# A change to a kernel

A Trainium2 kernel in raw Bass for eight cores. Each change is traced through the code before it is run; then its result is given, and at the end why.

## The inputs

From the reference program:

~~~python
kernel_name = 'mk_seq_postln_d1_jaxref_2048_860b9f'
def setup_inputs(seed: int = 0):
    np.random.seed(seed)
    _w = jnp.asarray
    def _L0_attn_setup():
        import jax, jax.numpy as jnp
        import numpy as np
        D_INNER = 2048
        D_STATE = 16
        DT_RANK = 128
        BATCH = 2
        SEQLEN = 2048
        key = jax.random.key(seed)
        ks = jax.random.split(key, 5)
        x = jax.random.normal(ks[0], (BATCH, SEQLEN, D_INNER), dtype=jnp.float32)
        x_proj_w = jax.random.normal(ks[1], (DT_RANK + 2 * D_STATE, D_INNER), dtype=jnp.float32) * (1.0 / np.sqrt(D_INNER))
        dt_proj_w = jax.random.normal(ks[2], (D_INNER, DT_RANK), dtype=jnp.float32) * (1.0 / np.sqrt(DT_RANK))
        dt_proj_b = jax.random.normal(ks[3], (D_INNER,), dtype=jnp.float32) * 0.1
        a_init = jnp.broadcast_to(jnp.arange(1, D_STATE + 1, dtype=jnp.float32)[None, :], (D_INNER, D_STATE))
        A_log = jnp.log(a_init)
        D_param = jnp.ones((D_INNER,), dtype=jnp.float32)
        return {'x': x, 'x_proj_w': x_proj_w, 'dt_proj_w': dt_proj_w, 'dt_proj_b': dt_proj_b, 'A_log': A_log, 'D_param': D_param}
    _L0_attn_in = _L0_attn_setup()
    def _L0_ffn_setup():
        import jax, jax.numpy as jnp
        import numpy as np
        EPS = 1e-07
        CURVATURE = 1.0
        MAX_NORM_RATIO = 0.99
        B, L, N, K = (4, 2048, 2048, 2048)
        def _ternary_init(key, n, k):
            rand = jax.random.normal(key, (n, k), dtype=jnp.float32)
            threshold = 0.5 * jnp.mean(jnp.abs(rand))
            return jnp.where(rand > threshold, 1.0, jnp.where(rand < -threshold, -1.0, 0.0)).astype(jnp.float32)
        key = jax.random.key(seed)
        kx, kw = jax.random.split(key)
        x = jax.random.normal(kx, (B, L, N), dtype=jnp.float32)
        weight = _ternary_init(kw, N, K)
        scale = jnp.full((K,), 1.0 / np.sqrt(N), dtype=jnp.float32)
        return {'x': x, 'weight': weight, 'scale': scale}
    _L0_ffn_in = _L0_ffn_setup()
    _d = {
        "L0_attn_x": _L0_attn_in["x"],
        "L0_attn_x_proj_w": _L0_attn_in["x_proj_w"],
        "L0_attn_dt_proj_w": _L0_attn_in["dt_proj_w"],
        "L0_attn_dt_proj_b": _L0_attn_in["dt_proj_b"],
        "L0_attn_A_log": _L0_attn_in["A_log"],
        "L0_attn_D_param": _L0_attn_in["D_param"],
        "L0_ffn_weight": _L0_ffn_in["weight"],
        "L0_ffn_scale": _L0_ffn_in["scale"],
    }
    _x0 = _d["L0_attn_x"]
    _d["L0_attn_x"] = jax.random.normal(jax.random.fold_in(jax.random.key(seed), 1), (8, 2048, 2048), dtype=_x0.dtype)
    del _x0
    return _d
~~~

## The kernel

This version passes the check below. Parts that the changes do not touch are left out, as marked.

~~~python
import numpy as np
import ml_dtypes
import concourse.bass as bass
import concourse.mybir as mybir
from concourse.bass_utils import run_bass_kernel_spmd
from contextlib import ExitStack
F32 = mybir.dt.float32
BF16 = mybir.dt.bfloat16
AF = mybir.ActivationFunctionType
ALU = mybir.AluOpType
L = 2048
DM = 2048
NST = 16
TL = 512
NCH = L // TL
NDT = DM // 128
NKT = 16
NTB = TL // 128
NP = NST // 2
STEPS = NDT * NP
NK = NCH * STEPS
NJ = NCH * NDT
# ... lines 23 to 25 left out
RD = 1.0 / DM
SEMS = (
    "const_in", "xpw_in", "dtw_in", "wc0", "wc1", "xq0", "xq1", "xq2",
    "xq3", "bct_in",
    "bc_scr", "ut0", "ut1", "ut2", "rt_in", "et0", "et1", "w0", "w1",
    "out_st", "memsets",
    "crep0", "crep2", "crep4", "crep6", "crep7", "ht0", "ht1", "ht2",
    "yt_mm", "bc_mm", "du_mm", "dpre_mm", "b_mm", "y_mm", "d_mm", "mean_mm",
# ... lines 34 to 46 stand in the diff
LAST = NCH - 1
S_MEAN = 10
S_MROW = 18
S_FFN = 13
S_RT = 13
S_SRR = (48, 52, 56, 60)
# ... lines 53 to 60 stand in the diff
S_BC = 90
S_DU = 106
S_XQ = (20, 30, 44, 74)
# ... lines 64 to 69 left out
P_STEP = 3
NR = 26
NG = 5
# ... lines 73 to 85 stand in the diff
    if tb is None:
        return base + ROWS.index(name) + 1
    return base + len(ROWS) + tb * len(PER_TB) + PER_TB.index(name) + 1
def n_last(name):
    return ROWS_LAST.index(name) + 1
# ... lines 91 to 94 left out
def r2_at(k, after):
    for c in range(LAST):
        for tb in range(NTB):
            if (c + 1) * STEPS + S_R2[tb] + after == k:
                return c, tb
    return None
# ... lines 101 to 104 left out
    return next(st for st in range(STEPS) if ffn_at(st) >= 17 * (kt + 1))
def partial_tiles():
    tiles = []
    for kt in range(NKT):
        st = P_FFN + sum(tiles) // P_STEP
        tiles.append(min((st - 16) // NP + 1, NDT - 2))
    return tiles
PART = partial_tiles()
def part_at(st):
# ... lines 114 to 123 stand in the diff
    return ("u_h", j + 1) if j < 2 else ("u", j - 1)
def gth(k):
    j, p = divmod(k, NP)
    return j * len(GP) + GP.index(p) + 1
class K:
    def build(s):
# ... lines 130 to 142 left out
        s.out_d = dr("out", [L, DM], F32, kind="ExternalOutput").ap()
        s.wbf_d = dr("wbf", [NKT, 128, NDT, 128], BF16, kind="Internal").ap()
        s.bcscr_d = dr("bcscr", [NP, 2 * TL], BF16, kind="Internal").ap()
        with ExitStack() as ctx:
            def sb(name, shape, dt):
                return ctx.enter_context(nc.sbuf_tensor(name, shape, dt))
# ... lines 149 to 156 left out
            s.eye_b = sb("eye_b", [128, 128], BF16)
            s.avg_b = sb("avg_b", [128, 128], BF16)
            s.sel_b = sb("sel_b", [128, 1], BF16)
            s.cw_scl = sb("cw_scl", [128, 1], F32)
            s.state = sb("state", [128, NDT, NST], BF16)
# ... lines 162 to 169 stand in the diff
            s.x_b = sb("x_b", [128, 24, TL], BF16)
            s.du_b = sb("du_b", [128, TL], BF16)
            s.bc32 = sb("bc32", [32, TL], BF16)
            s.bcT = sb("bcT", [128, NTB, 32], BF16)
            s.delta = sb("delta", [128, 3, TL], BF16)
            s.u_b = sb("u_b", [128, 2, TL], BF16)
            s.uT = sb("uT", [128, 3, NTB, 128], BF16)
            s.diagB = sb("diagB", [128, NP, NTB, 2, 128], BF16)
# ... lines 178 to 183 left out
            s.r_b = sb("r_b", [128, NR, TL], BF16)
            s.rT = sb("rT", [128, NTB, DM], BF16)
            s.w_sl = sb("w_sl", [128, 2, NDT, 128], BF16)
            s.e_k = sb("e_k", [128, 2, TL], BF16)
            s.eT = sb("eT", [128, NTB, DM], BF16)
            s.r2_b = sb("r2_b", [128, DM], F32)
            late_a = s.diagB[:].rearrange("p k b n t -> p (k b n t)"
                                          ).bitcast(F32)
# ... lines 192 to 198 stand in the diff
            s.ps_y = pb[:, 0:512]
# ... lines 200 to 206 stand in the diff
            s.sem = {nm: ctx.enter_context(nc.semaphore(nm)) for nm in SEMS}
            block = ctx.enter_context(nc.Block())
            block.sync(s.sync_program)
# ... lines 210 to 216 left out
    def part(s, kt):
        if kt == 15:
            return s.u_b[:].rearrange("p s t -> p (s t)").bitcast(F32)
        if kt in (9, 10):
            f = s.c_xpw[:].rearrange("p d r -> p (d r)").bitcast(F32)
            return f[:, (kt - 9) * TL:(kt - 8) * TL]
        if kt in (12, 13):
            f = s.c_dtw[:].bitcast(F32)
            return f[:, (kt - 12) * TL:(kt - 11) * TL]
        q = s.part_x(kt)
        return s.x_b[:, q:q + 2, :].rearrange("p s t -> p (s t)").bitcast(F32)
# ... lines 228 to 238 stand in the diff
        return s.C_rep[:, kt % NG, kt // NG % 2, :]
    def t(s, name):
        names = ("mean", "srr", "see", "r2sum", "r2sq", "lnq", "rq", "nmr",
                 "nm", "mm", "bq", "m2", "var", "ve", "epse", "lnve", "rs2",
                 "v2r", "v2", "lv", "v", "w", "num", "a", "d", "ld", "rd",
                 "f1", "o", "om", "lo", "ro", "f2", "ff", "srd", "w1",
                 "nm0", "sb", "ffe", "ffs", "mean2", "two", "arg", "c1")
        return s.tok[:, names.index(name), :]
    def sync_program(s, e):
        S = s.sem
# ... lines 249 to 257 left out
        for k in range(NK):
# ... lines 259 to 278 left out
            if c + 1 < NCH and st - (STEPS - 1) in GP:
                s.sync_crep(e, c + 1, st - (STEPS - 1))
            if 1 <= c < NCH and st + 1 in GP:
                s.sync_crep(e, c, st + 1)
            for g in range(NKT):
                if k == S_SUM - 4 + SUM_GAP * g:
# ... lines 285 to 316 stand in the diff
                e.wait_ge(S["e_ev"], n + 1)
                if kt == 0 and c > 0:
                    e.wait_ge(S["sq"], c * NTB)
                e.dma_start_transpose(
                    out=s.eT[:, :, kt * 128:(kt + 1) * 128],
                    in_=s.e_k[:, n % 2, :]
                ).then_inc(S["et1" if n % 2 else "et0"], 16)
    def sync_et_last(s, e, kt):
        S = s.sem
# ... lines 326 to 342 stand in the diff
        S = s.sem
        k = j * NP + TP[w]
# ... lines 345 to 352 left out
        S = s.sem
# ... lines 354 to 365 left out
    def sync_crep(s, e, c, p):
        S = s.sem
        if p == 0:
            e.wait_ge(S["bc_scr"], (c + 1) * 16)
        if c > 0:
            e.wait_ge(S["cmul"], gth(c * STEPS - NP + p))
# ... lines 372 to 375 left out
    def sync_ut(s, e, j):
        S = s.sem
        e.wait_ge(S[tile_u(j)[0]], tile_u(j)[1])
        if j >= 3:
            e.wait_ge(S["b_mm"], (j - 2) * NP)
# ... lines 381 to 387 stand in the diff
            e.wait_ge(S["r2"], c * NTB)
        e.dma_start_transpose(
            out=s.rT[:, :, i * 128:(i + 1) * 128],
            in_=s.r_b[:, (c * NDT + i) % NR, :]).then_inc(S["rt_in"], 16)
    def load_w(s, e, g):
        S = s.sem
# ... lines 394 to 398 left out
        if g >= NCH * NKT + 2:
            e.wait_ge(S["part_mm"], g - NCH * NKT - 1)
        elif g >= 2:
            e.wait_ge(S["ffn_mm"], g - 1)
        e.dma_start(out=s.w_sl[:, g % 2, 0:n, :],
                    in_=s.wbf_d[g % NKT, :, 0:n, :]
# ... lines 405 to 421 stand in the diff
        for q in range(4):
            s.gpsimd_x(e, 0, q)
# ... lines 424 to 428 left out
        for k in range(NK):
# ... lines 430 to 455 left out
            hit = r2_at(k, 5)
            if hit and hit[0] == LAST - 1:
                s.gpsimd_norm(e, hit[1])
# ... lines 459 to 466 stand in the diff
            e.wait_ge(S["d_mm"], (c * 4 + q - 6) * 4 + 4)
        j = c * NDT + q * 4
        xin = s.xT_d.rearrange("(dt p) l -> p dt l", p=128)[
            :, q * 4:q * 4 + 4, c * TL:(c + 1) * TL]
        e.dma_start(out=s.x_b[:, j % 24:j % 24 + 4, :], in_=xin
                    ).then_inc(S["xq%d" % q], 16)
    def tile_u(s, e, j, done):
        S = s.sem
# ... lines 475 to 480 left out
        e.tensor_tensor(s.u_b[:, j % 2, :], s.delta[:, j % 3, :],
                        s.x_slot(j), ALU.mult).then_inc(done, 1)
    def gpsimd_carry(s, e, j):
        S = s.sem
        e.wait_ge(S["a0"], j - NDT + 1)
        e.wait_ge(S["st_ev"], (j - NDT) * 2 + 2)
        if j - NDT >= 3:
            e.wait_ge(S["b_mm"], (j - 2) * NP)
# ... lines 489 to 493 left out
        S = s.sem
# ... lines 495 to 505 left out
    def diag_b(s, e, c, p, done):
        S = s.sem
        e.wait_ge(S["bct_in"], (c + 1) * 16)
        if c > 0:
            e.wait_ge(S["b_mm"], c * STEPS - NP + p + 1)
# ... lines 511 to 517 left out
        S = s.sem
# ... lines 519 to 527 left out
    def token_values(s, e, c, st):
        S = s.sem
        row = S["row"]
        t = s.t
        tt, ts = e.tensor_tensor, e.tensor_scalar
# ... lines 533 to 545 left out
        if st == S_V2:
            e.wait_ge(S["see"], (c + 1) * NTB)
            e.wait_ge(S["arow"], n_arow(c, "rs2"))
            tt(t("v2r"), t("see"), t("rs2"), ALU.mult).then_inc(row, 1)
# ... lines 550 to 552 left out
        if st == S_V2 + 2:
            e.wait_ge(S["arow"], n_arow(c, "w"))
            ts(t("num"), t("w"), -1.0, 1.0, ALU.mult, ALU.add
               ).then_inc(row, 1)
            ts(t("a"), t("v"), EPS_F, None, ALU.add).then_inc(row, 1)
            ts(t("w1"), t("w"), 1.0, None, ALU.add).then_inc(row, 1)
            after("w1")
            tt(t("d"), t("w1"), t("a"), ALU.mult).then_inc(row, 1)
        if st == S_V2 + 4:
            e.wait_ge(S["arow"], n_arow(c, "rd"))
            tt(t("f1"), t("num"), t("rd"), ALU.mult).then_inc(row, 1)
            after("f1")
            tt(t("o"), t("f1"), t("v"), ALU.mult).then_inc(row, 1)
            after("o")
            ts(t("om"), t("o"), EPS_F, None, ALU.max).then_inc(row, 1)
        if st == S_V2 + 6:
            e.wait_ge(S["arow"], n_arow(c, "ro"))
# ... lines 570 to 572 left out
            tt(t("ff"), t("f1"), t("f2"), ALU.mult).then_inc(row, 1)
    def token_mean(s, e, c, tb):
        row = s.sem["row"]
        t = s.t
        tt = e.tensor_tensor
        col = slice(tb, tb + 1)
# ... lines 579 to 581 left out
        e.wait_ge(row, n_row(c, "mm", tb))
        tt(t("bq")[:, col], t("epse")[:, col], t("mm")[:, col],
           ALU.subtract).then_inc(row, 1)
    def gpsimd_r2(s, e, c, tb):
        S = s.sem
        t = s.t
        row = S["row"]
# ... lines 589 to 595 stand in the diff
        e.tensor_scalar(t("nm0")[:, col], t("r2sum")[:, col], -RD, None,
                        ALU.mult).then_inc(row, 1)
        e.wait_ge(row, n_row(c, "nm0", tb))
        e.tensor_tensor(t("nm")[:, col], t("nm0")[:, col],
                        t("mean")[:, col], ALU.subtract).then_inc(row, 1)
        s.token_mean(e, c, tb)
    def gpsimd_norm(s, e, tb):
        S = s.sem
        t = s.t
        col = slice(tb, tb + 1)
        e.wait_ge(S["nmr"], n_a2(LAST - 1, tb))
# ... lines 607 to 627 stand in the diff
        for dt in range(NDT):
            if dt % 4 == 0:
# ... lines 630 to 633 left out
        e.wait_ge(S["du_ev"], 1)
        s.dpre_mm(e, 0, s.ps_f(1))
# ... lines 636 to 642 stand in the diff
            j, p = divmod(k, NP)
            if p == 0 and 2 <= j + 2 < NJ:
                s.tensor_dpre(e, j + 2)
            if 0 <= k + 1 < NK:
# ... lines 647 to 672 left out
    def tensor_dpre(s, e, j):
        S = s.sem
# ... lines 675 to 678 left out
        if dt == 3 and c > 0:
            e.wait_ge(S["mrow_ev"], c)
# ... lines 681 to 686 left out
        S = s.sem
# ... lines 688 to 701 left out
    def tensor_yt(s, e, k):
        S = s.sem
# ... lines 704 to 710 left out
        for tb in range(NTB):
            for n in range(2):
                mm = e.matmul(s.ps_y[:, tb * 128:(tb + 1) * 128],
# ... lines 714 to 717 left out
    def tensor_b(s, e, k):
        S = s.sem
# ... lines 720 to 730 left out
        for tb in range(NTB):
            for n in range(2):
                mm = e.matmul(
# ... lines 734 to 736 left out
            if tb == 0 and c > 0:
                if p == 0:
                    e.wait_ge(S["carry"], j - NDT + 1)
                e.matmul(s.ps_b[:, k % 2, 1, 0:1], s.eye_b[:],
                         s.carry[:, j % 3, p:p + 1], start=False, stop=True,
                         skip_group_check=True)
        mm.then_inc(S["b_mm"], 1)
    def tensor_misc(s, e, k, c, st):
        S = s.sem
# ... lines 746 to 770 left out
    def tensor_ffn(s, e, k, c, st):
        S = s.sem
        if c == 0 and st >= S_SUM and (st - S_SUM) % SUM_GAP == 0:
            g = (st - S_SUM) // SUM_GAP
            if g < NKT:
# ... lines 776 to 778 left out
                for dt in range(NDT):
                    mm = e.matmul(s.ps_f(g)[:, 0:128], s.avg_b[:],
# ... lines 781 to 806 left out
    def mrow_mm(s, e):
        for tb in range(NTB):
            e.matmul(s.ps_m[:, tb:tb + 1],
                     s.mean_b[:, tb * 128:(tb + 1) * 128],
                     s.sel_b[:, 0:1], start=True, stop=True,
                     skip_group_check=True).then_inc(s.sem["mrow_mm"], 1)
    def tensor_part(s, e, st):
        S = s.sem
        for m in range(part_at(st), part_at(st + 1)):
# ... lines 816 to 818 left out
            if i == 0:
                if kt < 2:
                    e.wait_ge(S["e_ev"], LAST * NKT - 1 + kt)
                else:
                    e.wait_ge(S["part_ev"], kt - 1)
                e.wait_ge(S["w1" if g % 2 else "w0"], (g // 2 + 1) * 16)
            if i == PART[kt] - 1:
                e.wait_ge(S["r_ev"], LAST * NDT + i + 1)
            mm = e.matmul(s.ps_f(kt), s.w_sl[:, g % 2, i, :],
                          s.r_b[:, (LAST * NDT + i) % NR, :],
                          start=(i == 0), stop=(i == PART[kt] - 1))
            if i == PART[kt] - 1:
                mm.then_inc(S["part_mm"], 1)
    def tensor_mean_last(s, e, dt):
        S = s.sem
        if dt == 0:
            e.wait_ge(S["sp_exp"], NJ)
        e.wait_ge(S["r_ev"], LAST * NDT + dt + 1)
# ... lines 837 to 839 left out
    def tensor_rest(s, e):
        S = s.sem
# ... lines 842 to 845 left out
        e.wait_ge(S["mean_ev"], NCH)
        s.ffn_mean(e, 0)
        s.ffn_mean(e, 1)
        s.mrow_mm(e)
        e.wait_ge(S["scan"], NK)
# ... lines 851 to 866 stand in the diff
            if kt < 2:
# ... lines 868 to 876 stand in the diff
        e.matmul(s.ps_late(kt), s.cw[:, kt, :], s.mean_b[:], start=False,
                 stop=True).then_inc(s.sem["ffn_mm"], 1)
    def scalar_program(s, e):
        S = s.sem
# ... lines 881 to 888 left out
        s.scalar_sp_exp(e, 0, s.ps_f(1))
        s.scalar_sp_ln(e, 0)
# ... lines 891 to 897 stand in the diff
            c, st = divmod(k, STEPS)
            j, p = divmod(k, NP)
            if k + 2 < NK:
                s.scalar_dae(e, k + 2)
            if p == 1 and j + 2 < NJ:
# ... lines 903 to 919 left out
            if c == 0 and st >= S_SUM + 2 and (st - S_SUM - 2) % SUM_GAP == 0:
                g = (st - S_SUM - 2) // SUM_GAP
                if g < NKT:
                    e.wait_ge(S["ffn_mm"], g + 1)
                    act(s.cw[:, g, :], s.ps_f(g)[:, 0:128], AF.Copy,
                        scale=s.cw_scl[:, 0:1]).then_inc(S["chi_ev"], 1)
# ... lines 926 to 932 left out
    def scalar_last(s, e):
        S = s.sem
        act = e.activation
        t = s.t
        for kt in range(NKT):
            if LAST * STEPS + part_done(kt) >= NK:
                s.scalar_part(e, kt)
# ... lines 940 to 960 stand in the diff
        act(t("lv"), t("v2"), AF.Ln).then_inc(S["arow_l"], 1)
        after("lv")
        act(t("v"), t("lv"), AF.Exp, scale=0.5).then_inc(S["arow_l"], 1)
        after("v")
        act(t("w"), t("v"), AF.Exp, scale=-2.0).then_inc(S["arow_l"], 1)
        e.wait_ge(S["row_t"], n_last("arg"))
        act(t("lnq"), t("arg"), AF.Ln).then_inc(S["arow_l"], 1)
# ... lines 968 to 975 stand in the diff
        if c > 0:
            e.wait_ge(S["bct_in"], c * 16)
# ... lines 978 to 980 left out
        S = s.sem
# ... lines 982 to 989 left out
        S = s.sem
# ... lines 991 to 993 left out
    def scalar_dae(s, e, k):
        S = s.sem
# ... lines 996 to 1001 left out
        e.activation(s.dae_x[:, k % 3, 0, :], s.delta[:, j % 3, :], AF.Exp,
                     scale=s.c_A[:, n:n + 1])
# ... lines 1004 to 1007 left out
        S = s.sem
# ... lines 1009 to 1022 left out
        S = s.sem
# ... lines 1024 to 1029 left out
    def scalar_r(s, e, j):
        S = s.sem
        e.wait_ge(S["d_mm"], j + 1)
        if j >= NR:
            old = (j - NR) // NDT
            e.wait_ge(S["ffn_mm"], (old + 2) * NKT)
            e.wait_ge(S["rt_in"], (old + 1) * NDT * 16)
        e.activation(s.r_b[:, j % NR, :], s.ps_y, AF.Copy
                     ).then_inc(S["r_ev"], 1)
    def scalar_part(s, e, kt):
        S = s.sem
        e.wait_ge(S["part_mm"], kt + 1)
        if kt < 4:
            e.wait_ge(S["d_mm"], LAST * NDT)
        elif kt in (9, 10):
            e.wait_ge(S["du_mm"], NCH * NDT)
            e.wait_ge(S["bc_mm"], NCH * NDT)
        elif kt in (12, 13):
            e.wait_ge(S["dpre_mm"], NJ)
        elif kt == 15:
            e.wait_ge(S["ut%d" % ((NJ - 2) % 3)], ((NJ - 2) // 3 + 1) * 16)
            e.wait_ge(S["ut%d" % ((NJ - 1) % 3)], ((NJ - 1) // 3 + 1) * 16)
        else:
            e.wait_ge(S["d_mm"], LAST * NDT + s.part_x(kt) + 2)
        e.activation(s.part(kt), s.ps_f(kt), AF.Copy,
                     scale=s.c_scl[:, kt:kt + 1]).then_inc(S["part_ev"], 1)
    def scalar_mean(s, e, c):
        S = s.sem
        e.wait_ge(S["mean_mm"], (c + 1) * NDT)
        e.wait_ge(S["ffn_mm"], (c + 1) * NKT)
        e.activation(s.mean_b[:], s.ps_m, AF.Copy).then_inc(S["mhi_ev"], 1)
    def scalar_mrow(s, e, c):
        S = s.sem
        e.wait_ge(S["mrow_mm"], (c + 1) * NTB)
        if c > 0:
            e.wait_ge(S["row"], n_row(c - 1, "var"))
        e.activation(s.t("mean"), s.ps_m[:, 0:NTB], AF.Copy
                     ).then_inc(S["mrow_ev"], 1)
    def scalar_srr(s, e, c, tb):
        S = s.sem
        if tb == 0:
            e.wait_ge(S["rt_in"], (c + 1) * NDT * 16)
            if c > 0:
                e.wait_ge(S["out_st"], c * NTB * 16)
                e.wait_ge(S["row"], n_row(c - 1, "var"))
        else:
            e.wait_ge(S["srr"], c * NTB + tb)
        e.activation(s.r2_b[:], s.rT[:, tb, :], AF.Square,
                     accum_out=s.t("srr")[:, tb:tb + 1]).then_inc(S["srr"], 1)
    def scalar_tokens(s, e, c, st):
        S = s.sem
        act = e.activation
        t = s.t
        def after(name):
            e.wait_ge(S["arow"], n_arow(c, name))
        def after_row(name, tb=None):
# ... lines 1086 to 1090 left out
        for kt in range(NKT):
            if st == kt_done(kt):
                n = c * NKT + kt
                e.wait_ge(S["ffn_mm"], n + NKT + 1)
                if n >= 2:
                    e.wait_ge(S["et1" if n % 2 else "et0"], n // 2 * 16)
                act(s.e_k[:, n % 2, :], s.ps_f(n), AF.Copy,
                    scale=s.c_scl[:, kt:kt + 1]).then_inc(S["e_ev"], 1)
        for tb in range(NTB):
            col = slice(tb, tb + 1)
# ... lines 1101 to 1103 left out
            if st == S_SEE[tb]:
                if tb == 0:
                    e.wait_ge(S["et0"], (c + 1) * NKT // 2 * 16)
                    e.wait_ge(S["et1"], (c + 1) * NKT // 2 * 16)
                    e.wait_ge(S["srr"], (c + 1) * NTB)
                else:
                    e.wait_ge(S["see"], n)
                act(s.r2_b[:], s.eT[:, tb, :], AF.Square,
                    accum_out=t("see")[:, col]).then_inc(S["see"], 1)
        if st == S_VAR + 1:
            after_row("ve")
            act(t("lnve"), t("ve"), AF.Ln).then_inc(S["arow"], 1)
            after("lnve")
            act(t("rs2"), t("lnve"), AF.Exp, scale=-1.0
                ).then_inc(S["arow"], 1)
# ... lines 1119 to 1135 left out
    def scalar_r2(s, e, k):
        S = s.sem
        act = e.activation
        t = s.t
        def after_row(c, name, tb=None):
            e.wait_ge(S["row"], n_row(c, name, tb))
        hit = r2_at(k, 0)
        if hit:
            c, tb = hit
            after_row(c, "ff")
            act(s.eT[:, tb, :], s.eT[:, tb, :], AF.Copy,
                scale=t("ff")[:, tb:tb + 1],
                accum_out=t("r2sum")[:, tb:tb + 1]).then_inc(S["fe"], 1)
        if r2_at(k, 3):
            s.scalar_r2sq(e, *r2_at(k, 3))
        if r2_at(k, 4):
            c, tb = r2_at(k, 4)
            col = slice(tb, tb + 1)
            n = n_a2(c, tb)
            after_row(c, "bq", tb)
            e.wait_ge(S["sq"], n)
            act(t("lnq")[:, col], t("r2sq")[:, col], AF.Ln, scale=RD,
                bias=t("bq")[:, col]).then_inc(S["lnq"], 1)
            e.wait_ge(S["lnq"], n)
            act(t("rq")[:, col], t("lnq")[:, col], AF.Exp, scale=-0.5
                ).then_inc(S["rq"], 1)
            e.wait_ge(S["rq"], n)
            act(t("nmr")[:, col], t("nm")[:, col], AF.Copy,
                scale=t("rq")[:, col]).then_inc(S["nmr"], 1)
        hit = r2_at(k, 5)
        if hit and hit[0] < LAST - 1:
            c, tb = hit
            col = slice(tb, tb + 1)
            e.wait_ge(S["nmr"], n_a2(c, tb))
            act(s.r2_b[:], s.r2_b[:], AF.Identity,
                scale=t("rq")[:, col], bias=t("nmr")[:, col]
                ).then_inc(S["o_ev"], 1)
    def scalar_r2sq(s, e, c, tb):
        S = s.sem
        e.wait_ge(S["r2"], c * NTB + tb + 1)
        e.activation(s.eT[:, tb, :], s.r2_b[:], AF.Square,
                     accum_out=s.t("r2sq")[:, tb:tb + 1]
                     ).then_inc(S["sq"], 1)
    def vector_program(s, e):
# ... lines 1180 to 1188 stand in the diff
            e.memset(s.cw_scl[q:q + 1, :], -float(DM)
                     ).then_inc(S["memsets"], 1)
        e.wait_ge(S["a_exp"], 1)
# ... lines 1192 to 1218 left out
        S = s.sem
# ... lines 1220 to 1223 left out
    def vector_last(s, e):
        S = s.sem
        s.vector_mean(e, NCH)
        for kt in range(NKT):
            e.wait_ge(S["ffn_mm"], NCH * NKT + kt + 1)
            e.wait_ge(S["part_ev"], kt + 1)
            e.scalar_tensor_tensor(
                s.e_last(kt), s.ps_late(kt), s.c_scl[:, kt:kt + 1],
# ... lines 1232 to 1267 stand in the diff
        row = S["row_t"]
        e.wait_ge(S["mrow_ev"], NCH)
        e.tensor_tensor(t("m2"), t("mean"), t("mean"), ALU.mult
                        ).then_inc(row, 1)
        e.wait_ge(S["srr"], NCH * NTB)
        e.tensor_scalar(t("srd"), t("srr"), RD, None, ALU.mult
                        ).then_inc(row, 1)
        e.wait_ge(row, n_last("srd"))
        e.tensor_tensor(t("var"), t("srd"), t("m2"), ALU.subtract
                        ).then_inc(row, 1)
        e.wait_ge(row, n_last("var"))
        e.tensor_scalar(t("ve"), t("var"), EPS_LN, None, ALU.add
                        ).then_inc(row, 1)
        e.wait_ge(row, n_last("ve"))
        e.tensor_scalar(t("epse"), t("ve"), EPS_LN, None, ALU.mult
                        ).then_inc(row, 1)
        e.reciprocal(t("rs2"), t("ve")).then_inc(row, 1)
        e.wait_ge(row, n_last("epse"))
        e.tensor_tensor(t("sb"), t("srd"), t("epse"), ALU.add
                        ).then_inc(row, 1)
    def last_scale(s, e):
        S = s.sem
# ... lines 1290 to 1302 stand in the diff
        ts(t("num"), t("w"), -1.0, 1.0, ALU.mult, ALU.add).then_inc(row, 1)
        ts(t("a"), t("v"), EPS_F, None, ALU.add).then_inc(row, 1)
        e.wait_ge(row, n_last("a"))
        e.scalar_tensor_tensor(t("d"), t("w"), 1.0, t("a"), ALU.add,
                               ALU.mult).then_inc(row, 1)
        e.wait_ge(row, n_last("d"))
        e.reciprocal(t("rd"), t("d")).then_inc(row, 1)
        e.wait_ge(row, n_last("rd"))
        tt(t("f1"), t("num"), t("rd"), ALU.mult).then_inc(row, 1)
        e.wait_ge(row, n_last("f1"))
        tt(t("o"), t("f1"), t("v"), ALU.mult).then_inc(row, 1)
        e.wait_ge(row, n_last("o"))
        ts(t("om"), t("o"), EPS_F, None, ALU.max).then_inc(row, 1)
        e.wait_ge(row, n_last("om"))
        e.reciprocal(t("ro"), t("om")).then_inc(row, 1)
        e.wait_ge(row, n_last("ro"))
        ts(t("f2"), t("ro"), MAXN, 1.0, ALU.mult, ALU.min).then_inc(row, 1)
        e.wait_ge(row, n_last("f2"))
        tt(t("ff"), t("f1"), t("f2"), ALU.mult).then_inc(row, 1)
    def last_norm(s, e):
        S = s.sem
# ... lines 1324 to 1351 stand in the diff
        j, p = divmod(k, NP)
        if p % 4 == 0 and j > 0:
            e.wait_ge(S["st_ev"], min(j - 1, NJ - NDT - 1) * 2 + p // 4 + 1)
        if k >= NP and p in TP:
            e.wait_ge(S["ht%d" % TP.index(p)], j * 16)
# ... lines 1357 to 1359 left out
        e.wait_ge(S["b_mm"], k + 1)
# ... lines 1361 to 1364 left out
        e.tensor_tensor_scan(
# ... lines 1366 to 1368 left out
            init, ALU.mult, ALU.add).then_inc(S["scan"], 1)
# ... lines 1370 to 1405 left out
~~~

## The check

Each version is built for the chip and then run in the instruction-level simulator with its race detector on. The run must end, and the outputs must be finite and agree with the reference within bounds. A version can fail by a data race, a semaphore race, a deadlock, NaN or inf, wrong values, a read of memory that it has not written, or a refusal by the build. The simulator fills memory that was never written with NaN and refuses most reads of bytes that still belong to an earlier tile. The race detector takes semaphore waits and drains, with what follows from them, as order. Queue order serves between TensorE's matmuls and transposes, except in the row-tile case below; on another engine it does not order a compute instruction's write after an earlier compute instruction's read, whatever the distance. It also counts as data races, when nothing orders them, two engines on one PSUM bank and 32-partition quadrant, reads included; two matmuls from different row tiles of one tiling mode into one bank and quadrant; and two Pool instructions in which different Q7 cores both read or both write the same 16 partitions, the cores being counted from each operand's start partition. A wait on an engine's compute instruction covers its earlier compute instructions. Most reads of SBUF or PSUM bytes last written under another tensor's name are refused, padding included.

## Change 1, to the kernel above

~~~diff
--- before.py
+++ after.py
@@ -34,13 +34,13 @@
     "mrow_mm", "ffn_mm",
     "a_exp", "d1_add", "d0", "a0", "carry", "zero_col", "bc_ev", "du_ev", "sp_exp", "sp_ln", "dae", "st_ev",
     "r_ev", "mhi_ev", "mean_ev", "mrow_ev", "chi_ev", "cw_ev", "e_ev", "srr", "see",
-    "arow", "fe", "sq", "lnq", "rq", "se_mm", "sq_l", "arow_l", "t_a", "t_p",
-    "nmr", "o_ev", "o_ev_v", "cr_l",
+    "arow", "fe", "sq", "lnq", "rq", "sq_l", "arow_l",
+    "nmr", "o_ev", "o_ev_l",
     "a_neg", "diag_d", "diag_h", "diag", "diag_c", "scan", "row", "row_t", "r2",
     "cmul", "u_h", "u",
-    "part_mm", "part_ev", "wr0", "wr1", "wp0", "wp1", "wp2", "wp3",
-    "el0", "el1", "el2", "e_ev_v", "o_ev_p",
-)
+    "part_mm", "part_ev", "wr0", "wr1", "st_mm",
+    "et_l", "out_p", "x_l", "s_ev", "e_ev_v", "o_ev_p",
+) + tuple("wl%d" % kt for kt in range(2, 16))
 TP = (1, 3, 5)
 GP = (0, 2, 4, 6, 7)
 NTP = len(TP)
@@ -53,8 +53,7 @@
 S_VAR = 62
 S_SEE = (71, 74, 77, 80)
 S_V2 = 82
-RT_LAST = (120, 121, 121, 123, 123, 125, 125, 127, 127, 127, 127, 127, 128,
-           128, 129, 136)
+RT_LAST = (120, 121, 121, 123, 123, 125, 125)
 S_WR = 100
 S_R2 = (89, 98, 107, 116)
 FFN_STEP = 5
@@ -73,13 +72,11 @@
 ROWS = ("m2", "srd", "var", "ve", "epse", "v2r", "v2", "num", "a", "w1", "d",
         "f1", "o", "om", "f2", "ff")
 PER_TB = ("nm0", "nm", "mm", "bq")
-ROWS_LAST = ("m2", "srd", "var", "ve", "epse", "rs2", "sb", "sums", "v2r",
-             "v2", "num", "a", "d", "rd", "f1", "o", "om", "ro", "f2", "ff",
-             "ffe", "ffs", "mean2", "two", "mm", "q1", "q", "arg", "nmr",
-             "c1")
+ROWS_LAST = ("m2", "srd", "var", "ve", "epse", "rs2", "sb", "v2r", "v2",
+             "num", "a", "d", "rd", "f1", "o", "om", "ro", "f2", "ff", "ffe",
+             "ffs", "mean2", "two", "mm", "q1", "q", "arg", "nmr")
 AROWS_LAST = ("lv", "v", "w", "lnq", "rq")
-PIECES = ((0, 8), (8, 13), (13, 16))
-NPC = len(PIECES)
+ST_LAG = 2
 AROWS = ("lnve", "rs2", "lv", "v", "w", "ld", "rd", "lo", "ro")
 def n_row(c, name, tb=None):
     base = c * (len(ROWS) + NTB * len(PER_TB))
@@ -114,10 +111,8 @@
     return min(max(P_STEP * (st - P_FFN), 0), sum(PART))
 def part_done(kt):
     return P_FFN - (-sum(PART[:kt + 1]) // P_STEP)
-def rest_in(kt):
-    if kt < 2:
-        return "wr%d" % kt, 16
-    return "wp%d" % (kt % 4), (kt + 2) // 4 * 16
+def rest_at(kt):
+    return sum(NDT - PART[q] for q in range(4, kt))
 def mean_last(dt):
     return max(107 + dt, NP * dt + 17)
 def tile_u(j):
@@ -162,8 +157,7 @@
             s.cw = sb("cw", [128, NKT, 128], BF16)
             s.mean_b = sb("mean_b", [128, TL], BF16)
             s.tok = sb("tok", [128, 44, NTB], F32)
-            s.acc = sb("acc", [128, 2, NTB, NPC], F32)
-            s.sums = sb("sums", [128, 2, NTB], F32)
+            s.zero_b = sb("zero_b", [128, 3 * NTB], BF16)
             s.d0_f = sb("d0_f", [128, 1], F32)
             s.a0_f = sb("a0_f", [128, NP], F32)
             s.carry = sb("carry", [128, 3, NP], BF16)
@@ -192,7 +186,7 @@
             late_b = s.h[:].rearrange("p k n t -> p (k n t)").bitcast(F32)
             s.r2_late = (s.r2_b[:], late_a[:, 0:DM], late_a[:, DM:2 * DM],
                          late_b[:, 0:DM])
-            s.junk_late = late_b[:, DM:2 * DM]
+            s.prod = s.h[:, 4:8, :, :].rearrange("p k n t -> p (k n) t")
             pa = ctx.enter_context(nc.psum_tensor("pa", [128, 2048], F32))
             pb = ctx.enter_context(nc.psum_tensor("pb", [128, 2048], F32))
             s.ps_b = pa[:].rearrange("p (k n t) -> p k n t", k=2, n=2)
@@ -200,7 +194,7 @@
             s.ps_late = lambda kt: (
                 pb[:, 512 + kt % 6 * 512:1024 + kt % 6 * 512] if kt % 6 < 2
                 else pa[:, (kt % 6 - 2) * 512:(kt % 6 - 1) * 512])
-            s.ps_se = pb[:, 0:NTB]
+            s.ps_st = pb[:, 0:3 * NTB]
             s.ps_f = lambda g: pb[:, 512 + g % 2 * 512:1024 + g % 2 * 512]
             s.ps_m = pb[:, 1536:2048]
             s.ps_bc = pb[0:32, 1536:2048]
@@ -228,11 +222,26 @@
     def part_x(s, kt):
         return {0: 16, 1: 18, 2: 20, 3: 22, 4: 0, 5: 2, 6: 4, 7: 6, 8: 8,
                 11: 10, 14: 12}[kt]
-    def w_rest(s, kt):
-        if kt % 4 >= 2:
-            return s.w_sl[:, kt % 2, :, :]
-        q = 12 + 4 * (kt % 4)
-        return s.r_b[:, q:q + 4, :].rearrange("p s (d k) -> p (s d) k", k=128)
+    def w_rest(s, kt, dt):
+        if kt >= 4:
+            q = (rest_at(kt) + dt - PART[kt]) * 128
+            return s.diagB[:].rearrange("p k b n t -> p (k b n t)"
+                                        )[:, q:q + 128]
+        if kt >= 2:
+            return s.w_sl[:, kt % 2, dt, :]
+        q = 12 + 4 * kt + dt // 4
+        return s.r_b[:, q, dt % 4 * 128:dt % 4 * 128 + 128]
+    def w_rest_in(s, kt):
+        n = PART[kt]
+        if kt >= 4:
+            q = rest_at(kt) * 128
+            return s.diagB[:].rearrange("p k b n t -> p (k b n t)")[
+                :, q:q + (NDT - n) * 128].rearrange("p (d k) -> p d k", k=128)
+        if kt >= 2:
+            return s.w_sl[:, kt % 2, n:NDT, :]
+        q = 12 + 4 * kt
+        return s.r_b[:, q:q + 4, :].rearrange("p s (d k) -> p (s d) k", k=128
+                                              )[:, n:NDT, :]
     def e_last(s, kt):
         if kt < 2 * NG:
             return s.g[:, kt % NG, kt // NG, :]
@@ -285,32 +294,29 @@
                     s.load_w(e, g)
             if 0 < c < NCH:
                 s.sync_tokens(e, c - 1, st)
-            for i in range(NDT):
-                if k == LAST * STEPS + RT_LAST[i]:
-                    s.sync_rt(e, LAST, i)
+            for i, at in enumerate(RT_LAST):
+                if k == LAST * STEPS + at:
+                    s.transpose_r(e, LAST, i)
             if r2_at(k, 6) and c < LAST:
                 s.sync_out(e, *r2_at(k, 6))
-            if r2_at(k, 9) and c == LAST:
-                s.sync_out(e, *r2_at(k, 9))
-        for i in range(NDT):
-            if LAST * STEPS + RT_LAST[i] >= NK:
-                s.sync_rt(e, LAST, i)
+        for i in range(len(RT_LAST), NDT):
+            s.transpose_r(e, LAST, i)
         for kt in range(NKT):
             s.sync_et_last(e, kt)
         for i in range(2 * NTB):
             tb, half = divmod(i, 2)
             row = LAST * TL + tb * 128
             col = slice(half * DM // 2, (half + 1) * DM // 2)
-            e.wait_ge(S["o_ev_v"], i + 1)
+            e.wait_ge(S["o_ev_l"], i + 1)
             e.dma_start(out=s.out_d[row:row + 128, col],
-                        in_=s.r2_late[tb][:, col]
-                        ).then_inc(S["out_st"], 16)
-        e.wait_ge(S["out_st"], (LAST * NTB + 2 * NTB) * 16)
+                        in_=s.r2_late[tb][:, col]).then_inc(S["out_st"], 16)
+        e.wait_ge(S["out_p"], NTB * 16)
+        e.wait_ge(S["out_st"], (LAST - 1 + 2) * NTB * 16)
     def sync_tokens(s, e, c, st):
         S = s.sem
         i, off = divmod(st - S_RT, 2)
         if off == 0 and 0 <= i < NDT:
-            s.sync_rt(e, c, i)
+            s.transpose_r(e, c, i)
         for kt in range(NKT):
             if st == kt_done(kt):
                 n = c * NKT + kt
@@ -326,17 +332,13 @@
         e.wait_ge(S["e_ev_v"], kt + 1)
         if kt == 0:
             e.wait_ge(S["sq"], LAST * NTB)
-        pc = next(q for q in range(NPC) if kt < PIECES[q][1])
         e.dma_start_transpose(
             out=s.eT[:, :, kt * 128:(kt + 1) * 128], in_=s.e_last(kt)
-        ).then_inc(S["el%d" % pc], 16)
+        ).then_inc(S["et_l"], 16)
     def sync_out(s, e, c, tb):
         S = s.sem
         row = c * TL + tb * 128
-        if c == LAST - 1:
-            e.wait_ge(S["o_ev_p"], tb + 1)
-        else:
-            e.wait_ge(S["o_ev"], c * NTB + tb + 1)
+        e.wait_ge(S["o_ev"], c * NTB + tb + 1)
         e.dma_start(out=s.out_d[row:row + 128, :], in_=s.r2_b[:]
                     ).then_inc(S["out_st"], 16)
     def sync_ht(s, e, j, w):
@@ -381,7 +383,7 @@
         e.dma_start_transpose(out=s.uT[:, j % 3, :, :],
                               in_=s.u_b[:, j % 2, :]
                               ).then_inc(S["ut%d" % (j % 3)], 16)
-    def sync_rt(s, e, c, i):
+    def transpose_r(s, e, c, i):
         S = s.sem
         e.wait_ge(S["r_ev"], c * NDT + i + 1)
         if i == 0 and c > 0:
@@ -405,17 +407,15 @@
                     ).then_inc(S["w1" if g % 2 else "w0"], 16)
     def load_w_rest(s, e, kt):
         S = s.sem
-        n = PART[kt]
         if kt < 2:
             e.wait_ge(S["ffn_mm"], NCH * NKT)
             e.wait_ge(S["rt_in"], LAST * NDT * 16)
         elif kt < 4:
             e.wait_ge(S["part_mm"], NKT - 3 + kt)
         else:
-            e.wait_ge(S["ffn_mm"], NCH * NKT + kt - 3)
-        e.dma_start(out=s.w_rest(kt)[:, n:NDT, :],
-                    in_=s.wbf_d[kt, :, n:NDT, :]
-                    ).then_inc(S[rest_in(kt)[0]], 16)
+            e.wait_ge(S["b_mm"], NK)
+        e.dma_start(out=s.w_rest_in(kt), in_=s.wbf_d[kt, :, PART[kt]:NDT, :]
+                    ).then_inc(S["wr%d" % kt if kt < 2 else "wl%d" % kt], 16)
     def gpsimd_program(s, e):
         S = s.sem
         e.dma_start(out=s.c_xpw[:], in_=s.xpw_d).then_inc(S["xpw_in"], 16)
@@ -459,8 +459,16 @@
         s.gpsimd_cmul(e, NK - 1)
         for kt in range(2, NKT):
             s.load_w_rest(e, kt)
-        for tb in (1, 3):
-            s.norm_r(e, tb, S["t_p"])
+        for kt in range(NKT):
+            s.gpsimd_prod(e, kt)
+    def gpsimd_prod(s, e, kt):
+        S = s.sem
+        e.wait_ge(S["e_ev_v"], kt + 1)
+        if kt >= 4:
+            e.wait_ge(S["st_mm"], kt - 3)
+        e.tensor_tensor(s.prod[:, 4 + kt % 4, :], s.e_last(kt),
+                        s.r_b[:, (LAST * NDT + kt) % NR, :], ALU.mult
+                        ).then_inc(S["x_l"], 1)
     def gpsimd_x(s, e, c, q):
         S = s.sem
         if c * 4 + q >= 6:
@@ -589,7 +597,9 @@
         col = slice(tb, tb + 1)
         n = c * NTB + tb
         e.wait_ge(S["fe"], n + 1)
-        if n > 0:
+        if c == LAST - 1 and tb > 0:
+            e.wait_ge(S["out_p"], tb * 16)
+        elif n > 0:
             e.wait_ge(S["out_st"], n * 16)
         e.tensor_tensor(s.r2_b[:], s.eT[:, tb, :], s.rT[:, tb, :], ALU.add
                         ).then_inc(S["r2"], 1)
@@ -607,21 +617,10 @@
         e.tensor_scalar(s.r2_b[:], s.r2_b[:], t("rq")[:, col],
                         t("nmr")[:, col], ALU.mult, ALU.add
                         ).then_inc(S["o_ev_p"], 1)
-    def norm_r(s, e, tb, done):
-        S = s.sem
-        col = slice(tb, tb + 1)
-        scale, bias = s.t("rq")[:, col], s.t("nmr")[:, col]
-        e.wait_ge(S["rt_in"], NJ * 16)
-        e.wait_ge(S["row_t"], n_last("nmr"))
-        for half in range(2):
-            cols = slice(half * DM // 2, (half + 1) * DM // 2)
-            out, r = s.r2_late[tb][:, cols], s.rT[:, tb, cols]
-            if tb % 2 == 0:
-                e.activation(out, r, AF.Identity, scale=scale, bias=bias
-                             ).then_inc(done, 1)
-            else:
-                e.tensor_scalar(out, r, scale, bias, ALU.mult, ALU.add
-                                ).then_inc(done, 1)
+        row = (LAST - 1) * TL + tb * 128
+        e.wait_ge(S["o_ev_p"], tb + 1)
+        e.dma_start(out=s.out_d[row:row + 128, :], in_=s.r2_b[:]
+                    ).then_inc(S["out_p"], 16)
     def tensor_program(s, e):
         S = s.sem
         e.wait_ge(S["xpw_in"], 16)
@@ -636,7 +635,7 @@
         e.wait_ge(S["bc_ev"], 1)
         s.dpre_mm(e, 1, s.ps_m)
         e.wait_ge(S["const_in"], 80)
-        e.wait_ge(S["memsets"], 8)
+        e.wait_ge(S["memsets"], 9)
         e.wait_ge(S["diag_d"], NDT)
         for k in range(-1, NK + LAG):
             c, st = divmod(k, STEPS)
@@ -851,16 +850,27 @@
         for kt in range(2, NKT):
             s.ffn_rest(e, kt, PART[kt], NDT)
             s.ffn_mean(e, kt)
-        e.wait_ge(S["mrow_ev"], NCH)
-        for tb in range(NTB):
-            for kt in range(NKT):
-                if tb == 0:
-                    e.wait_ge(S["e_ev_v"], kt + 1)
-                mm = e.matmul(s.ps_se[:, tb:tb + 1],
-                              s.e_last(kt)[:, tb * 128:(tb + 1) * 128],
-                              s.avg_b[:, 0:1], start=(kt == 0),
+            if kt == 2:
+                e.wait_ge(S["mrow_ev"], NCH)
+                e.matmul(s.ps_st, s.eye_b[:], s.zero_b[:], start=True,
+                         stop=False, skip_group_check=True)
+            if kt >= ST_LAG:
+                s.sums_mm(e, kt - ST_LAG)
+        for kt in range(NKT - ST_LAG, NKT):
+            s.sums_mm(e, kt)
+    def sums_mm(s, e, kt):
+        S = s.sem
+        e.wait_ge(S["e_ev_v"], kt + 1)
+        for q, ap in enumerate((s.e_last(kt), s.prod[:, kt % 4, :],
+                                s.prod[:, 4 + kt % 4, :])):
+            if q > 0:
+                e.wait_ge(S["sq_l" if q == 1 else "x_l"], kt + 1)
+            for tb in range(NTB):
+                mm = e.matmul(s.ps_st[:, q * NTB + tb:q * NTB + tb + 1],
+                              ap[:, tb * 128:(tb + 1) * 128],
+                              s.avg_b[:, 0:1], start=False,
                               stop=(kt == NKT - 1), skip_group_check=True)
-        mm.then_inc(S["se_mm"], 1)
+        mm.then_inc(S["st_mm"], 1)
     def ffn_rest(s, e, kt, first, end):
         S = s.sem
         if first == PART[kt]:
@@ -868,9 +878,9 @@
                 e.wait_ge(S["part_ev"], NKT - 1 + kt)
             elif kt >= 6:
                 e.wait_ge(S["e_ev_v"], kt - 5)
-            e.wait_ge(S[rest_in(kt)[0]], rest_in(kt)[1])
+            e.wait_ge(S["wr%d" % kt if kt < 2 else "wl%d" % kt], 16)
         for dt in range(first, end):
-            e.matmul(s.ps_late(kt), s.w_rest(kt)[:, dt, :],
+            e.matmul(s.ps_late(kt), s.w_rest(kt, dt),
                      s.r_b[:, (LAST * NDT + dt) % NR, :],
                      start=(dt == PART[kt]), stop=False)
     def ffn_mean(s, e, kt):
@@ -891,7 +901,7 @@
         s.scalar_sp_exp(e, 1, s.ps_m)
         s.scalar_sp_ln(e, 1)
         e.wait_ge(S["a_neg"], 1)
-        e.wait_ge(S["memsets"], 8)
+        e.wait_ge(S["memsets"], 9)
         s.scalar_dae(e, 0)
         s.scalar_dae(e, 1)
         for k in range(NK):
@@ -940,21 +950,14 @@
         s.scalar_r(e, NJ - 1)
         s.scalar_mean(e, LAST)
         s.scalar_mrow(e, LAST)
-        for tb in range(NTB):
-            s.scalar_srr(e, LAST, tb)
-        for pc, (first, end) in enumerate(PIECES):
-            e.wait_ge(S["el%d" % pc], (end - first) * 16)
-            for tb in range(NTB):
-                n = pc * NTB + tb
-                if pc == 0 and tb == 0:
-                    e.wait_ge(S["srr"], NCH * NTB)
-                if n >= 2:
-                    e.wait_ge(S["sq_l"], n - 1)
-                act(s.r2_b[:, tb % 2 * 1024:tb % 2 * 1024
-                           + (end - first) * 128],
-                    s.eT[:, tb, first * 128:end * 128], AF.Square,
-                    accum_out=s.acc[:, 0, tb, pc:pc + 1]
-                    ).then_inc(S["sq_l"], 1)
+        for kt in range(NKT):
+            if kt < 2 * NTB and kt % 2 == 0:
+                s.scalar_srr(e, LAST, kt // 2)
+            e.wait_ge(S["e_ev_v"], kt + 1)
+            if kt >= 4:
+                e.wait_ge(S["st_mm"], kt - 3)
+            act(s.prod[:, kt % 4, :], s.e_last(kt), AF.Square
+                ).then_inc(S["sq_l"], 1)
         def after(name):
             e.wait_ge(S["arow_l"], AROWS_LAST.index(name) + 1)
         e.wait_ge(S["row_t"], n_last("v2"))
@@ -968,8 +971,13 @@
         after("lnq")
         act(t("rq"), t("lnq"), AF.Exp, scale=-0.5).then_inc(S["arow_l"], 1)
         after("rq")
-        s.norm_r(e, 0, S["t_a"])
-        s.norm_r(e, 2, S["t_a"])
+        e.wait_ge(S["row_t"], n_last("nmr"))
+        for i in range(2 * NTB):
+            tb, half = divmod(i, 2)
+            out = s.r2_late[tb][:, half * DM // 2:(half + 1) * DM // 2]
+            e.wait_ge(S["s_ev"], i + 1)
+            act(out, out, AF.Identity, scale=t("rq")[:, tb:tb + 1],
+                bias=t("nmr")[:, tb:tb + 1]).then_inc(S["o_ev_l"], 1)
     def scalar_bc(s, e, c):
         S = s.sem
         e.wait_ge(S["bc_mm"], (c + 1) * NDT)
@@ -1180,9 +1188,10 @@
         S = s.sem
         e.memset(s.dae_x[:, :, 1, 0:1], 0.0).then_inc(S["zero_col"], 1)
         e.memset(s.avg_b[:], RD).then_inc(S["memsets"], 1)
+        e.memset(s.zero_b[:], 0.0).then_inc(S["memsets"], 1)
         e.memset(s.sel_b[:], 0.0).then_inc(S["memsets"], 1)
         e.memset(s.cw_scl[:], 0.0).then_inc(S["memsets"], 1)
-        e.wait_ge(S["memsets"], 3)
+        e.wait_ge(S["memsets"], 4)
         for q in (0, 32):
             e.memset(s.sel_b[q:q + 1, :], 1.0).then_inc(S["memsets"], 1)
         for q in (0, 32, 64):
@@ -1232,36 +1241,8 @@
                 s.part(kt), ALU.mult, ALU.add).then_inc(S["e_ev_v"], 1)
             if kt == 9:
                 s.last_variance(e)
-            if kt >= 11 and kt < 15:
-                s.cross(e, 0, kt - 11)
-        for pc in (1, 2):
-            for tb in range(NTB):
-                s.cross(e, pc, tb)
         s.last_scale(e)
         s.last_norm(e)
-        for i in range(2 * NTB):
-            tb, half = divmod(i, 2)
-            cols = slice(half * DM // 2, (half + 1) * DM // 2)
-            e.wait_ge(S["t_p" if tb % 2 else "t_a"], tb // 2 * 2 + half + 1)
-            e.wait_ge(S["row_t"], n_last("c1"))
-            e.scalar_tensor_tensor(
-                s.r2_late[tb][:, cols], s.eT[:, tb, cols],
-                s.t("c1")[:, tb:tb + 1], s.r2_late[tb][:, cols],
-                ALU.mult, ALU.add).then_inc(S["o_ev_v"], 1)
-    def cross(s, e, pc, tb):
-        S = s.sem
-        first, end = PIECES[pc]
-        n = pc * NTB + tb
-        if tb == 0:
-            e.wait_ge(S["el%d" % pc], (end - first) * 16)
-            e.wait_ge(S["rt_in"], NJ * 16)
-        if n >= 2:
-            e.wait_ge(S["cr_l"], n - 1)
-        e.scalar_tensor_tensor(
-            s.junk_late[:, tb % 2 * 1024:tb % 2 * 1024 + (end - first) * 128],
-            s.eT[:, tb, first * 128:end * 128], 1.0,
-            s.rT[:, tb, first * 128:end * 128], ALU.mult, ALU.mult,
-            accum_out=s.acc[:, 1, tb, pc:pc + 1]).then_inc(S["cr_l"], 1)
     def last_variance(s, e):
         S = s.sem
         t = s.t
@@ -1290,13 +1271,10 @@
         t = s.t
         row = S["row_t"]
         ts, tt = e.tensor_scalar, e.tensor_tensor
-        e.wait_ge(S["sq_l"], NPC * NTB)
-        e.wait_ge(S["cr_l"], NPC * NTB)
-        e.tensor_reduce(s.sums[:].rearrange("p s b -> p (s b)"),
-                        s.acc[:].rearrange("p s b q -> p (s b) q"),
-                        mybir.AxisListType.X, ALU.add).then_inc(row, 1)
-        e.wait_ge(row, n_last("sums"))
-        tt(t("v2r"), s.sums[:, 0, :], t("rs2"), ALU.mult).then_inc(row, 1)
+        see = s.ps_st[:, NTB:2 * NTB]
+        e.wait_ge(S["st_mm"], NKT)
+        e.scalar_tensor_tensor(t("v2r"), see, float(DM), t("rs2"), ALU.mult,
+                               ALU.mult).then_inc(row, 1)
         e.wait_ge(row, n_last("v2r"))
         ts(t("v2"), t("v2r"), EPS_F * EPS_F, None, ALU.max).then_inc(row, 1)
         e.wait_ge(S["arow_l"], AROWS_LAST.index("w") + 1)
@@ -1324,28 +1302,36 @@
         t = s.t
         row = S["row_t"]
         tt, stt = e.tensor_tensor, e.scalar_tensor_tensor
-        e.wait_ge(S["se_mm"], 1)
+        mean_e, see, ser = (s.ps_st[:, q * NTB:(q + 1) * NTB]
+                            for q in range(3))
         e.wait_ge(row, n_last("ff"))
-        tt(t("ffe"), s.ps_se, t("ff"), ALU.mult).then_inc(row, 1)
-        tt(t("ffs"), s.sums[:, 0, :], t("ff"), ALU.mult).then_inc(row, 1)
+        tt(t("ffe"), mean_e, t("ff"), ALU.mult).then_inc(row, 1)
+        tt(t("ffs"), see, t("ff"), ALU.mult).then_inc(row, 1)
         e.wait_ge(row, n_last("ffe"))
         tt(t("mean2"), t("ffe"), t("mean"), ALU.add).then_inc(row, 1)
         e.wait_ge(row, n_last("ffs"))
-        stt(t("two"), s.sums[:, 1, :], 2.0, t("ffs"), ALU.mult, ALU.add
+        stt(t("two"), ser, 2.0, t("ffs"), ALU.mult, ALU.add
             ).then_inc(row, 1)
         e.wait_ge(row, n_last("mean2"))
         tt(t("mm"), t("mean2"), t("mean2"), ALU.mult).then_inc(row, 1)
         e.wait_ge(row, n_last("two"))
         tt(t("v2r"), t("two"), t("ff"), ALU.mult).then_inc(row, 1)
         e.wait_ge(row, n_last("q1"))
-        stt(t("v2"), t("v2r"), RD, t("sb"), ALU.mult, ALU.add
-            ).then_inc(row, 1)
+        tt(t("v2"), t("v2r"), t("sb"), ALU.add).then_inc(row, 1)
         e.wait_ge(row, n_last("q"))
         tt(t("arg"), t("v2"), t("mm"), ALU.subtract).then_inc(row, 1)
-        e.wait_ge(S["arow_l"], AROWS_LAST.index("rq") + 1)
-        stt(t("nmr"), t("mean2"), -1.0, t("rq"), ALU.mult, ALU.mult
-            ).then_inc(row, 1)
-        tt(t("c1"), t("ff"), t("rq"), ALU.mult).then_inc(row, 1)
+        e.wait_ge(S["et_l"], NKT * 16)
+        e.wait_ge(S["rt_in"], NJ * 16)
+        for i in range(2 * NTB):
+            tb, half = divmod(i, 2)
+            cols = slice(half * DM // 2, (half + 1) * DM // 2)
+            stt(s.r2_late[tb][:, cols], s.eT[:, tb, cols],
+                t("ff")[:, tb:tb + 1], s.rT[:, tb, cols], ALU.mult, ALU.add
+                ).then_inc(S["s_ev"], 1)
+            if i == 0:
+                e.wait_ge(S["arow_l"], AROWS_LAST.index("rq") + 1)
+                stt(t("nmr"), t("mean2"), -1.0, t("rq"), ALU.mult, ALU.mult
+                    ).then_inc(row, 1)
     def vector_scan(s, e, k):
         S = s.sem
         c = k // STEPS
~~~

### Trace

**Step 1. Hunks, in order.**
- SEMS: drops se_mm, t_a, t_p, o_ev_v, cr_l, wp0-3, el0-2. Adds o_ev_l, st_mm, et_l, out_p, x_l, s_ev, wl2-wl15.
- RT_LAST: cut to 7 entries, the rest move after the loop.
- ROWS_LAST: loses sums and c1. PIECES becomes ST_LAG = 2.
- rest_in becomes rest_at, a tile offset into diagB.
- acc and sums are replaced by zero_b, [128, 12] BF16.
- junk_late is replaced by prod, a view of h[:, 4:8].
- ps_se (4 columns) becomes ps_st (12 columns) at pb column 0.
- w_rest, w_rest_in: kt >= 4 live in diagB, kt 2-3 in w_sl, kt 0-1 in r_b.
- Sync: sync_rt is renamed; the output of chunk LAST-1 leaves the sync queue; the final waits use out_p and out_st.
- sync_et_last uses one semaphore, et_l. sync_out loses its o_ev_p branch.
- load_w_rest: kt >= 4 waits b_mm.
- Pool: gpsimd_prod added, norm_r removed, gpsimd_norm issues its own store on out_p, gpsimd_r2 waits out_p for chunk LAST-1, tb > 0.
- TensorE: memsets 9, zero matmul, sums_mm, new weight semaphores.
- ScalarE: squares per kt into prod, srr interleaved, final in-place affine.
- VectorE: zero_b memset, cross removed, last_scale and last_norm rewritten.

**Step 2. Memsets and row counts.** VectorE issues avg_b, zero_b, sel_b, cw_scl: 4, and waits for 4. Then 2 for sel_b rows and 3 for cw_scl rows: 9. TensorE and ScalarE wait 9. The rows issued are m2, srd, var, ve, epse, rs2, sb, v2r, v2, num, a, d, rd, f1, o, om, ro, f2, ff, ffe, ffs, mean2, two, mm, q1, q, arg, nmr, which is 28 and in list order; nmr is the only increment after arg. These agree.

**Step 3. Is prod free when it is written?** Four planes of h are 4 x 2 x 512 BF16, 8 KiB; late_b[:, 0:DM] is the first 8 KiB, so prod and r2_late[3] are disjoint. The first writers wait `e_ev_v` 1. VectorE issues that after every scan, behind ffn_mm 65. TensorE reaches that after mean_ev 4, which follows ScalarE's last scalar_mean, placed after `scalar_r(NJ - 1)` with `d_mm` 64. The last y work has by then consumed the ht transposes and the cmul products; the inner waits of tensor_yt are left out. No unordered reader appears in printed lines. Reuse: kt = 4 waits st_mm 1, which is sums_mm(0) complete; kt = 15 waits st_mm 12, which is sums_mm(11), the previous user of plane 3. Sound.

**Step 4. Operands of the Pool product.** e_last(kt) and r_b[(48 + kt) % 26] are both SBUF [128, 512] BF16: slots 22-25, then 0-11. The weights for kt 0 and 1 sit in slots 12-19. No overlap, and no PSUM operand for Pool.

**Step 5. ps_st accumulation.** The zero matmul has start=True over 12 columns, then every statistic uses start=False. The Trainium skill's PSUM page says one first_mm clears the bank's bits and later matmuls accumulate where the bit is set; the zero matmul sets all 12 columns. The bank previously held ps_y, last read by scalar_r, which the mrow_ev wait covers. VectorE reads only after st_mm 16. Scaling: avg_b is 1/2048; v2r multiplies see by 2048, and two and q1 now carry RD already, so dropping RD in q is right.

**Step 6. diagB weights.** `e.wait_ge(S["b_mm"], NK)` means all diagB reads are over. The views for r2_late[1] and [2] overlap the weights, but s_ev writes come after st_mm 16, behind every ffn_rest. The room is 64 tiles of 256 bytes; the total depends on P_FFN, which is left out, so it cannot be formed.

**Step 7. Who now raises out_st, and who waits on it?** Constants: NCH = 4, LAST = 3, NTB = 4, STEPS = 128. Sync stores remain under `if r2_at(k, 6) and c < LAST`. r2_at(k, 6) hits in k-chunks 1, 2, 3 for output chunks 0, 1, 2; the condition keeps k-chunks 1 and 2. That is 8 stores, 8 x 16 = 128. The first is k = 128 + 89 + 6 = 223, the last k = 256 + 116 + 6 = 378. The four stores of output chunk 2 now raise out_p, to 64. The only other out_st increments are the eight half stores at the end, giving 256, which matches `(LAST - 1 + 2) * NTB * 16` = 4 x 4 x 16.

The Pool waits: chunk 2, tb = 0 has n = 8 and waits out_st 128, reachable. tb = 1, 2, 3 wait out_p 16, 32, 48, raised by gpsimd_norm for the preceding tb. For tb = 0 the norm at offset 5 (step 94) is before tb = 1's r2 at step 98 or just after. These close.

**Step 8. The remaining out_st waiter.** scalar_srr is printed in full and no hunk touches it: `if c > 0: e.wait_ge(S["out_st"], c * NTB * 16)`. For c = 1 it asks for 64, which output chunk 0 supplies; for c = 2 it asks for 128, output chunks 0 and 1. For c = 3 it asks for 3 x 4 x 16 = 192. Only 128 has been raised, since chunk 2's four stores went to out_p. Can the end stores supply the other 64? They wait `e.wait_ge(S["o_ev_l"], i + 1)`, and o_ev_l is raised by ScalarE in scalar_last after its loop over kt. That loop's first trip, kt = 0, calls `s.scalar_srr(e, LAST, 0)`, the very instruction that waits. ScalarE runs its stream in order, so o_ev_l stays 0.

**Step 9. The spread.** sq_l stays 0, so TensorE stops in sums_mm(0) at `sq_l` 1; st_mm stays 0, and Pool stops at kt = 4 on st_mm 1. VectorE's kt = 9 last_variance waits srr 16 and stops earlier still if ffn_mm runs out. Sync waits for further e_ev_v or for o_ev_l 1. Nothing is outstanding that could raise out_st. The cycle is closed: ScalarE waits out_st 192, sync waits o_ev_l 1, which ScalarE owes.

**Step 10. Could something fail before that?** Semaphore names rise by 8 net, against 256 in the hardware. The Pool store of r2_b waits o_ev_p tb + 1, and the next r2_b writer waits out_p. No earlier race is found in printed lines.

**Step 11. Weighing.** The stall in step 8 is certain on every schedule and needs no hidden line: one waiter still counts stores that were moved to another semaphore. The unformed diagB total is only a possibility of a build refusal. The forecast is a deadlock at ScalarE's first srr of the last chunk.

Verdict before the run: it deadlocks (chance of passing: 3 in 100).

### Result

The version deadlocked.

~~~text
DeadlockException: Deadlock detected!
simulate(): machine quiescent with 5 timeline(s) still parked — deadlock:
  Core 0: PE waits for ACT, ACT waits for SP, SP waits for DVE, DVE waits for PE.
  Core 0: PE is stuck at I-13063 (EventSemaphore, just before kernel.py:869): sq_l (Sem165) is 0 and must be >= 1. ACT I-16601 (Activation, kernel.py:959) would add 1, but comes 4 instructions after I-16597, where ACT is stuck; 15 more instructions would add to it.
  Core 0: ACT is stuck at I-16597 (EventSemaphore, just before kernel.py:1085): out_st (Sem119) is 128 and must be >= 192. SP I-1347 (DMACopy, kernel.py:311) would add 16, but comes 27 instructions after I-1320, where SP is stuck; 7 more instructions would add to it.
  Core 0: SP is stuck at I-1320 (EventSemaphore, just before kernel.py:335): e_ev_v (Sem191) is 3 and must be >= 4. DVE I-18938 (TensorScalarPtr, kernel.py:1239) would add 1, but comes 2 instructions after I-18936, where DVE is stuck; 12 more instructions would add to it.
  Core 0: DVE is stuck at I-18936 (EventSemaphore, just before kernel.py:1239): ffn_mm (Sem138) is 67 and must be >= 68. PE I-13081 (Matmult, kernel.py:887) would add 1, but comes 18 instructions after I-13063, where PE is stuck; 12 more instructions would add to it.
  Core 0: PL is stuck at I-3156 (EventSemaphore, just before kernel.py:469): e_ev_v (Sem191) is 3 and must be >= 4. DVE I-18938 (TensorScalarPtr, kernel.py:1239) would add 1, but comes 2 instructions after I-18936, where DVE is stuck; 12 more instructions would add to it.
~~~

## Trying a fix

Step 8 found this fault. ACT at I-16597 is the `out_st` wait in `scalar_srr` for the last chunk: it asks 192, reads 128, and the missing 64 now go to `out_p`. The four other stuck engines follow from it, as step 9 foresaw in outline.

~~~diff
--- before.py
+++ after.py
@@ -1079,5 +1079,8 @@
             e.wait_ge(S["rt_in"], (c + 1) * NDT * 16)
             if c > 0:
-                e.wait_ge(S["out_st"], c * NTB * 16)
+                if c == LAST:
+                    e.wait_ge(S["out_p"], NTB * 16)
+                else:
+                    e.wait_ge(S["out_st"], c * NTB * 16)
                 e.wait_ge(S["row"], n_row(c - 1, "var"))
         else:
~~~

Pool's four stores of chunk 2 raise `out_p` to 64 without anything ACT still owes, so the wait clears once `r2_b` has been read out. Chunks 1 and 2 keep their `out_st` counts of 64 and 128. The code behind the stall has not run yet: the accumulation in `ps_st`, the BF16 products and the in-place affine could hide a race or a wrong value, though the printed waits order them. A pass is likely. Chance of passing: 84 in 100.

The patched version passed the check.

The run confirms that the stall is gone and that nothing behind it fails the check; the patched version was not run on a chip. The patch cures the fault: ScalarE still rewrites `r2_b` only after Pool's last store has read it, and no part of the change is given up. The forecast's "The code behind the stall has not run yet" is too broad: Pool, then stuck on `e_ev_v` 4, had already issued three products, and TensorE, stuck on `sq_l` 1, had already issued the zero matmul and the four `e_last(0)` matmuls into `ps_st`.

## Why change 1 failed

The rule is that a wait needs increments that do not themselves depend on the waiter's instructions behind that wait. The code and the message show it, and the Trainium skill's hang-debugging page lists unsatisfiable semaphore waits as a cause of hangs. Before the change, sync made all twelve whole-row stores of the first three chunks on the one semaphore, so the old target was reachable. A chip would hang too (not run).

The trace in hindsight. Step 8 decided it. Two statements of step 9 are false. "Pool stops at kt = 4 on st_mm 1": Pool is stuck at e_ev_v 4, needed by `gpsimd_prod` at kt = 3, since e_ev_v is 3. "sync waits o_ev_l 1": SP is stuck earlier, at e_ev_v 4 in `sync_et_last`, and the printed cycle is PE, ACT, SP, DVE, PE. The owed o_ev_l is real but lies further on in SP's stream. Step 10's "the next r2_b writer waits out_p" holds only for the stores of tb 0 to 2: after the store of tb 3 the next writer is the last chunk's `scalar_srr`, which in the failing version waits out_st, as step 8 found. Step 3 rested partly on left-out lines of `tensor_yt`, and step 6 left the diagB total open because P_FFN is not printed. The patched version, which differs only in `scalar_srr`, settles for the checker that neither is a fault.

To carry over. When a change moves some of a buffer's stores to another semaphore, recompute every remaining wait on the old one, in unedited functions too, and compare each target with the increments still reachable before it.
